# A change to a kernel

A Trainium2 kernel in raw Bass. Each change is traced through the code before it is run; then its result is given, and at the end why.

## The inputs

The reference program's inputs, by name, type and shape:

~~~text
L0_attn_a_x: float32 [4, 1024, 128]
L0_attn_a_Wqkv: float32 [384, 128]
L0_attn_a_bqkv: float32 [384]
L0_attn_a_Wo: float32 [128, 128]
L0_attn_a_bo: float32 [128]
L0_attn_b_W_in: float32 [2, 512, 128]
L0_attn_b_conv_w: float32 [2, 256, 4]
L0_attn_b_conv_b: float32 [2, 256]
L0_attn_b_W_x: float32 [2, 40, 256]
L0_attn_b_W_dt: float32 [2, 256, 8]
L0_attn_b_b_dt: float32 [2, 256]
L0_attn_b_A_log: float32 [2, 256, 16]
L0_attn_b_D: float32 [2, 256]
L0_attn_b_W_out: float32 [2, 128, 256]
L0_ffn_gate_weight: float32 [8, 128]
L0_ffn_shared_gate_up: float32 [1876, 128]
L0_ffn_shared_down: float32 [128, 938]
L0_ffn_experts_gate_up: float32 [8, 1876, 128]
L0_ffn_experts_down: float32 [8, 128, 938]
~~~

## The kernel

This version passes the check below. Parts that the changes do not touch are left out, as marked.

~~~python
from collections import namedtuple
from contextlib import ExitStack
import concourse.bass as bass
from concourse import mybir
import numpy as np
F32 = mybir.dt.float32
BF16 = mybir.dt.bfloat16
I32 = mybir.dt.int32
U32 = mybir.dt.uint32
ALU = mybir.AluOpType
ACT = mybir.ActivationFunctionType
AX = mybir.AxisListType
ds = bass.ds
P = 128
B, T, D = 4, 1024, 128
NT = B * T // P
TPB = T // P
EPS = 1e-5
H, HD = 16, 8
HG = 32 // HD
NG = H // HG
NW = P // 32
# ... lines 23 to 27 left out
E, I = 8, 938
NC = -(-I // P)
FULL = (NC - 1) * P
# ... lines 31 to 34 left out
EXPERT = GU + NC * D
CA = 4
LODGERS = 8
SLOTS = 2 * NT + E - 1
UNROLL = 4
QUARTERS = 4
BATCH = 4
# ... lines 42 to 47 stand in the diff
HALF = DI // P
STREAMS = 2
XR = 2 * NS + RANK
SEG = 512
# ... lines 52 to 59 left out
def hybrid_block_kernel(nc, a, out):
    ctx = ExitStack()
    with ctx:
# ... lines 63 to 66 left out
        X = sb("X", [P, NT * D])
# ... lines 68 to 72 left out
        row_stats = sb("row_stats", [P, NT, 6])
# ... lines 74 to 76 left out
        before = sb("before", [P, P])
# ... lines 78 to 89 left out
        x_s = X[:].rearrange("p (b k d) -> p b k d", k=TPB, d=D)
# ... lines 91 to 95 left out
        def load_expert(sp, n, done):
            sp.dma_start(experts[:, n * EXPERT:(n + 1) * EXPERT], a["experts"][:, n * EXPERT:(n + 1) * EXPERT]).then_inc(done, 16)
# ... lines 98 to 107 left out
        def lodge(columns, rows=P):
            room[0] += columns
            return spare[0:rows, room[0] - columns:room[0]]
# ... lines 111 to 113 left out
        xn = lodge(SEG)
# ... lines 115 to 123 left out
        row_summed = sem("row_summed")
        s_out = sem("s_out")
        summed = [0]
# ... lines 127 to 131 left out
        def row_sums(dve, t):
            dve.bn_stats(row_stats[:, ds(t, 1), :], X[:, ds(t * D, D)]).then_inc(row_summed, 1)
        def whole(x):
            return x
        def variances(dve, s_stats, s_var, of=whole, nth=1, done=None):
            halves, mu, var, gap = of(row_stats[:]), of(mean[:]), of(rstd[:]), of(apart[:])
            at = lambda k: halves[..., k]
            dve.wait_ge(row_summed, done or summed[0])
            dve.tensor_tensor(mu, at(1), at(4), ALU.add)
            dve.tensor_tensor(gap, at(1), at(4), ALU.subtract)
            dve.tensor_tensor(var, at(2), at(5), ALU.add).then_inc(s_stats, 1)
            dve.wait_ge(s_stats, nth * 2 - 1)
            dve.tensor_scalar(mu, mu, 0.5, None, ALU.mult)
            dve.tensor_scalar(var, var, 1.0 / D, EPS, ALU.mult, ALU.add)
            dve.scalar_tensor_tensor(gap, gap, 0.25, gap, ALU.mult, ALU.mult).then_inc(s_stats, 1)
            dve.wait_ge(s_stats, nth * 2)
            dve.tensor_tensor(var, var, gap, ALU.add).then_inc(s_var, 1)
        def inverses(dve, s_std, s_rstd, nth=1, of=whole):
            dve.wait_ge(s_std, nth)
            dve.reciprocal(of(rstd[:]), of(rstd[:])).then_inc(s_rstd, 1)
            dve.wait_ge(s_rstd, nth)
# ... lines 153 to 158 stand in the diff
        first_up_ps = edge.enter_context(nc.psum_tensor("first_up_ps", [P, 4, SEG], F32))
        first_cols = sb("first_cols", [P, SEG], scope=edge)
        first_gated = sb("first_gated", [P, NC * P], scope=edge)
        first_hT = sb("first_hT", [P, 2, NC * P], scope=edge)
# ... lines 163 to 165 left out
        GROUP = SEG // P
        FIRST_TILES = lambda x: x[:, 0:GROUP]
# ... lines 168 to 170 left out
        def ahead_up(pe, made, c, k):
            at = GU_AT + (k * (NC - 1) + c) * P
# ... lines 173 to 181 left out
        def attention():
            scope = ExitStack()
            with scope:
                def tb(name, shape, dt=F32):
                    return sb(name, shape, dt, scope)
                def ts(name):
                    spent.append(sem("at_" + name, scope))
                    return spent[-1]
# ... lines 190 to 197 left out
                bias = tb("bias", [P, D])
                xn = tb("xn", [P, 2, D])
# ... lines 200 to 214 left out
                power = tb("power", [P, NT])
# ... lines 216 to 231 left out
                s_first_centred, s_first_ln = ts("first_centred"), ts("first_ln")
# ... lines 233 to 237 left out
                def at(n, r):
                    return n * B + r
# ... lines 240 to 245 left out
                def guesses(pool, nth, of):
                    pool.wait_ge(s_var, nth)
                    pool.tensor_tensor(of(guess[:]), of(rstd[:]), of(power[:]), ALU.pow).then_inc(s_guess, 1)
                def inverted(dve, nth, of):
                    r0, g, var = of(guess[:]), of(apart[:]), of(rstd[:])
# ... lines 251 to 253 left out
                    dve.scalar_tensor_tensor(g, g, -0.5, var, ALU.mult, ALU.mult).then_inc(s_newton, 1)
                    dve.wait_ge(s_newton, 2 * nth)
                    dve.scalar_tensor_tensor(var, g, 1.5, r0, ALU.add, ALU.mult).then_inc(s_inverse, 1)
# ... lines 257 to 271 left out
                with nc.Block() as block:
# ... lines 273 to 282 left out
                    def _(pool):
                        pool.memset(power[:], -0.5).then_inc(s_zero, 1)
# ... lines 285 to 292 left out
                        def body(n, r):
# ... lines 294 to 300 left out
                            if alive(n, r + 5):
# ... lines 302 to 309 left out
                                pool.tensor_tensor(x, X[:, ds(j * D, D)], mean[:, ds(j, 1)].to_broadcast([P, D]), ALU.subtract).then_inc(s_centred, 1)
# ... lines 311 to 314 left out
                            if isinstance(n, int) and at(n, r) in FIRST_AT:
                                pool.wait_ge(s_inverse, 4)
                                for j in FIRST_AT[at(n, r)]:
                                    x = first_rows[:, j * D:(j + 1) * D]
                                    pool.tensor_tensor(x, X[:, j * D:(j + 1) * D], mean[:, j:j + 1].to_broadcast([P, D]), ALU.subtract).then_inc(s_first_centred, 1)
                                    pool.wait_ge(s_first_centred, j + 1)
                                    pool.tensor_tensor(x, x, rstd[:, j:j + 1].to_broadcast([P, D]), ALU.mult).then_inc(s_first_ln, 1)
                            if alive(n, r + 1):
# ... lines 323 to 325 left out
                                pool.tensor_tensor(sc[:, s], sc[:, s],
                                                   top[:, s, :].unsqueeze(2).to_broadcast([P, H, KW]), ALU.subtract).then_inc(s_sub, 1)
# ... lines 328 to 331 left out
                                pool.tensor_tensor(x, x, bias[:], ALU.add).then_inc(s_biased, 1)
# ... lines 333 to 340 left out
                    def _(act):
# ... lines 342 to 345 left out
                        def body(n, r):
# ... lines 347 to 370 left out
                            if alive(n, r + 3):
# ... lines 372 to 379 left out
                                act.activation(kT[:, b, 32:32 + P], qkv_ps[:, 1, :], ACT.Identity, bias=bqkv[:, 1:2]).then_inc(s_qk, 1)
                            if alive(n, r + 3):
# ... lines 382 to 384 left out
                                for odd in range(2):
                                    keys = slice(64 * odd, 64 * odd + 64)
                                    own = v[keys, b, :, 0:PAIR - 2].rearrange("p h (w o e) -> p w h o e", w=NW, o=2)[:, :, :, odd, :]
                                    ins = act.activation(own, v_ps[keys, :].rearrange("p (w h e) -> p w h e", w=NW, e=HD), ACT.Copy)
                                ins.then_inc(s_v, 1)
                                if isinstance(t, int) and t == 1:
                                    act.wait_ge(s_bias, 1)
                                    act.activation(bias[:], turn_ps[:, 0, :], ACT.Copy).then_inc(s_bias, 1)
# ... lines 393 to 409 left out
                    def _(dve):
# ... lines 411 to 426 left out
                        def add_out(t, j, ps):
# ... lines 428 to 430 left out
                            dve.tensor_tensor(x, x, summed_in(ps), ALU.add).then_inc(s_x, 1)
# ... lines 432 to 434 left out
                        def add_mask(t, s):
                            first = isinstance(t, int) and t < B
                            dve.wait_ge(s_score, t + 1)
                            wait(dve, s_exp, t - 1)
                            dve.tensor_tensor(sc[:, s].rearrange("p (g h) k -> p g h k", g=NG), score_ps[:, :, 0:HG * KW].rearrange("p g (h k) -> p g h k", h=HG),
                                              mask[:, int(first), :].unsqueeze(1).unsqueeze(1).to_broadcast([P, NG, HG, KW]), ALU.add).then_inc(s_mask, 1)
                        def tops(t, s):
                            dve.wait_ge(s_mask, t + 1)
                            wait(dve, s_sub, t - 1)
                            dve.tensor_reduce(top[:, s, :], sc[:, s], AX.X, ALU.max).then_inc(s_top, 1)
# ... lines 445 to 501 left out
                    def _(pe):
# ... lines 503 to 528 left out
                        def body(n, r):
# ... lines 530 to 543 left out
                            if alive(n, r + 3):
# ... lines 545 to 547 left out
                                pe.transpose(qkv_ps[:, 0, :], xn[:, (r + 3) % 2, :], ident[:]).then_inc(s_x_turned, 1)
# ... lines 549 to 570 left out
                            if isinstance(n, int) and at(n, r) == NEXT - 1:
                                pe.wait_ge(s_qk, NT)
                                pe.wait_ge(s_v, NT)
                                pe.wait_ge(s_first_ln, GROUP)
# ... lines 575 to 638 left out
        def ffn(n):
            scope = ExitStack()
            with scope:
                def tb(name, shape, dt=F32):
                    return sb(f"f{n}_" + name, shape, dt, scope)
                def ts(name):
                    made = sem(f"f{n}_" + name, scope)
                    if n == 0:
                        spent_ffn.append(made)
                    return made
                def pb(name, shape):
                    return inner.enter_context(nc.psum_tensor(f"f{n}_" + name, shape, F32))
                rows = tb("rows", [P, NT, D])
# ... lines 652 to 664 left out
                with inner:
                    def tb(name, shape, dt=F32):
                        return sb(f"f{n}_" + name, shape, dt, inner)
# ... lines 668 to 673 left out
                    first = passing[:, SEG + 2 * D:SEG + 2 * D + NT * E].rearrange("p (t e) -> p t e", e=E) if n else tb("first", [P, NT, E])
# ... lines 675 to 703 left out
                    A, B_, Z = slice(0, CA * P), slice(CA * P, FULL), slice(FULL, NC * P)
                    WB, WZ = FULL - CA * P, slice(FULL - CA * P, FULL - CA * P + P)
                    GATE_Z, LOW, HIGH = up_ps[0:ITAIL, 2, WZ], slice(0, ITAIL), slice(TAIL_AT, TAIL)
                    s_stats, s_var, s_std, s_rstd = ts("stats"), ts("var"), ts("std"), ts("rstd")
                    s_ln, s_logit = ts("ln"), ts("logit")
                    s_turn, s_cols = made.s_turn, made.s_cols
                    s_r, s_shift, s_rexp, s_taken, s_count, s_route = (ts(x) for x in ("r", "shift", "rexp", "taken", "count", "route"))
                    s_written, s_hot, s_inverted, s_take = ts("written"), ts("hot"), ts("inverted"), ts("take")
                    s_xin, s_tx, s_xT2 = [ts("xin0"), ts("xin1")], ts("tx"), ts("xT")
                    s_upA, s_upB, s_gA, s_gB, s_gZ, s_hA, s_hB = (ts(x) for x in ("upA", "upB", "gA", "gB", "gZ", "hA", "hB"))
                    s_weights, s_down, s_y = (ts(x) for x in ("weights", "down", "y"))
                    s_upS, s_gS, s_hS = made.s_up, made.s_gate, made.s_h
                    s_dS = ts("dS")
                    s_yS, s_tS, s_xS, s_late, s_sum = (ts(x) for x in ("yS", "tS", "xS", "late", "sum"))
                    s_home, s_g = [ts("home0"), ts("home1")], [ts(f"g{c}") for c in range(QUARTERS)]
                    GROUPS = NT // GROUP
# ... lines 720 to 726 left out
                    def lagging(beside):
                        def after(g, c):
                            k = g * NC + c - LAG
                            if k >= 0:
                                beside(*divmod(k, NC))
# ... lines 732 to 734 left out
                    def columns_of(t, many):
                        return made.cols[:, t * P:(t + many) * P] if t < GROUP else cols[:, t * P:(t + many) * P]
                    def chunk_rows(c):
                        return slice(0, P) if c < NC - 1 else HIGH
                    def shared(chunk, end, groups, after=lambda g, c: None):
                        for k, g in enumerate(groups):
                            for c in range(NC):
                                chunk(g, c, k > 0)
# ... lines 743 to 750 stand in the diff
                    def run(fori, body, before=lambda m: None):
                        def turn(m):
                            before(m)
                            for i in range(UNROLL):
# ... lines 755 to 761 left out
                    with nc.Block() as block:
                        @block.vector
                        def _(dve):
                            count = [0]
                            def own(ins):
                                count[0] += 1
                                ins.then_inc(s_r, 1)
                                dve.wait_ge(s_r, count[0])
                            def per_token(x):
                                return x.unsqueeze(2).to_broadcast([P, NT, E])
                            variances(dve, s_stats, s_var)
                            if n == 0:
                                ahead_product(dve, made, 1)
                            inverses(dve, s_std, s_rstd)
                            def normalise_rows(g):
                                for t in range(g * GROUP, (g + 1) * GROUP):
                                    ins = layernorm(dve, rows[:, t, :], t)
                                ins.then_inc(s_ln, 1)
# ... lines 780 to 785 left out
                            def shift():
                                dve.wait_ge(s_logit, 1)
                                own(dve.tensor_reduce(red[:], logits, AX.X, ALU.max))
                                dve.tensor_tensor(probs, logits, per_token(red[:]), ALU.subtract).then_inc(s_shift, 1)
                            def candidates(it, best):
                                own(dve.tensor_reduce(best[:], it[:], AX.X, ALU.max))
# ... lines 792 to 804 left out
                            def choose_second():
                                choose(second)
                                dve.tensor_tensor(taken, first[:], second[:], ALU.add).then_inc(s_taken, 1)
# ... lines 808 to 813 left out
                            def count_tiles():
                                dve.wait_ge(s_count, 1)
                                own(dve.tensor_copy(sums[:], count_ps[:, 1]))
                                for e in range(E):
                                    ins = dve.tensor_tensor_scan(upto[:, :, e], ones_tile[:], sums[:, :, e], 0.0, ALU.mult, ALU.add)
# ... lines 819 to 854 left out
                            def mark(b):
# ... lines 856 to 860 left out
                                for k in range(2):
                                    ins = dve.tensor_tensor(marked[b % 2][:, :, k * SLOTS:(k + 1) * SLOTS], in_tile[b % 2], spread_out(marks[:, k, :], SLOTS), ALU.mult)
                                ins.then_inc(s_hot, 1)
# ... lines 864 to 890 left out
                            def end(g):
                                dve.wait_ge(s_tS, g + 1)
                                dve.tensor_tensor(X[:, ds(g * SEG, SEG)], X[:, ds(g * SEG, SEG)], ta_ps[:], ALU.add).then_inc(s_xS, 1)
                            def beside(g, c):
                                if g == 0:
                                    if c + 2 < GROUPS:
                                        normalise_rows(c + 2)
                                    elif c == NC - 1:
                                        shift()
                                else:
                                    k = (g - 1) * NC + c
# ... lines 902 to 909 left out
                            dve.wait_ge(s_dS, len(EARLY_GROUPS) * NC)
# ... lines 911 to 913 left out
                            def body(t, s, i):
# ... lines 915 to 926 left out
                                if exists(t - 1):
                                    k = t - 1
                                    wait(dve, s_home[1 - s], (k - (1 - s)) * 8)
                                    dve.tensor_copy(back_to[:, 1 - s:2 - s], home_row[:, ds(k, 1)])
                                    dve.wait_ge(s_down, t)
# ... lines 932 to 937 stand in the diff
                                    if n == 0 and g is G1 and j < NT - GROUP:
                                        final.append(j)
                                    dve.wait_ge(s_g[j * QUARTERS // NT], 32)
# ... lines 941 to 961 stand in the diff
                                for j in range(NT - GROUP, NT):
                                    row_sums(dve, j)
                        @block.scalar
                        def _(act):
# ... lines 966 to 968 left out
                            deviations(act, s_var, s_std)
                            def beside(g, c):
                                if g == 0 and c + 1 < GROUPS:
                                    copy_columns(c + 1)
                                if g == 1 and c == 0:
                                    act.wait_ge(s_shift, 1)
                                    act.activation(probs, probs, ACT.Exp).then_inc(s_rexp, 1)
                            def chunk(g, c, follows):
                                if made_ahead(g, c):
                                    return
                                k = g * NC + c
                                act.wait_ge(s_upS, k + 1)
                                wait(act, s_hS, k - 1)
                                act.activation(gates[chunk_rows(c), c % 2, :], up_ps[0:P if c < NC - 1 else ITAIL, 2 * (c % 2), :], ACT.Silu).then_inc(s_gS, 1)
                                if follows and c == 0:
                                    copy_out(g - 1)
                            def copy_out(g):
                                act.wait_ge(s_dS, g * NC + NC)
# ... lines 987 to 994 left out
                            def keep_late():
                                act.wait_ge(s_route, 1)
                                act.activation(late_cols[:], cols[:, LATE_GROUPS[0] * SEG:GROUPS * SEG], ACT.Copy).then_inc(s_late, 1)
                            shared(chunk, end_early, EARLY_GROUPS, lagging(beside))
                            def body(t, s, i):
                                if exists(t):
# ... lines 1001 to 1006 left out
                                    act.wait_ge(s_upB, t + 1)
                                    act.activation(gated[:, B_], GATE_B[:, 0:WB], ACT.Silu).then_inc(s_gB, 1)
                                    act.activation(gated[HIGH, Z], GATE_Z, ACT.Silu).then_inc(s_gZ, 1)
                                    if isinstance(t, int) and t == 1:
# ... lines 1011 to 1018 stand in the diff
                            def first_silu(h):
                                act.wait_ge(s_first_conv, h + 1)
                                act.activation(first_u[:, h, :], (tb_ps, xt_ps)[h][:], ACT.Silu, bias=conv_b[:, h:h + 1])
                            def end_late(g):
                                if n == 0:
                                    act.wait_ge(s_pre, FIRST_WEIGHTS)
# ... lines 1025 to 1028 left out
                            shared(chunk, end_late, LATE_GROUPS, beside_late)
                        @block.tensor
                        def _(pe):
                            pe.wait_ge(experts_in, EXPERTS_IN)
                            def turn(g):
                                wait(pe, s_cols, g - 1)
                                pe.wait_ge(s_ln, 1 if g == 1 else g + 1)
                                for i in range(GROUP):
                                    mm = pe.transpose((ta_ps, tb_ps)[g % 2][:, i * P:(i + 1) * P], rows[:, g * GROUP + i, :], ident[:])
                                mm.then_inc(s_turn, 1)
                            def logits(g):
                                pe.wait_ge(s_cols, g + 1)
                                for t in range(g * GROUP, (g + 1) * GROUP):
# ... lines 1042 to 1049 left out
                            def beside(g, c):
# ... lines 1051 to 1054 left out
                                elif (g, c) != (1, COUNT_AFTER):
                                    b = (g - 2) * NC + c - 1 - MARK_AFTER
# ... lines 1057 to 1082 left out
                            def down(g, c):
# ... lines 1084 to 1086 left out
                                pe.wait_ge(s_hS, g * NC + (c + 1))
                                pe.matmul(y_ps[:], experts[w, DOWN_AT + c * D:DOWN_AT + (c + 1) * D], acts[c % 2][w], start=(c == 0), stop=(c == NC - 1), skip_group_check=True).then_inc(s_dS, 1)
# ... lines 1089 to 1155 left out
                            def beside_late(g, c):
                                if n == 0 and (g, c) == (LATE_GROUPS[1], 2):
                                    pe.wait_ge(s_first_ln, 1)
                                    for t in range(GROUP):
                                        mm = pe.transpose(tb_ps[:, t * P:(t + 1) * P], xn[:, t * P:(t + 1) * P], ident[:])
                                    mm.then_inc(s_first_turn, 1)
# ... lines 1162 to 1167 left out
                            def end_late(g):
                                if n == 0:
                                    pe.wait_ge(s_pads, 2)
# ... lines 1171 to 1180 left out
                        def _(sp):
# ... lines 1182 to 1187 left out
                            for c in range(QUARTERS):
                                j = slice(c * NT // QUARTERS, (c + 1) * NT // QUARTERS)
                                sp.wait_ge(s_ln, (c + 1) * GROUPS // QUARTERS)
                                sp.dma_start(tokens_out[n].rearrange("(t p) d -> p t d", p=P)[:, j, :], rows[:, j, :]).then_inc(s_written, 16)
                            for q in range(2):
                                sp.wait_ge(s_home[q], (SLOTS + 1 - q) // 2 * 16)
                            def load_taps(l, done):
                                sp.dma_start(conv_w[:, l].rearrange("p k d -> p (k d)"), a["m_taps"][:, l * TAPS * DI:(l + 1) * TAPS * DI].to_broadcast([P, TAPS * DI])).then_inc(done, 16)
                            if n == 0:
                                load_taps(0, s_pre)
                                for dst, name in first_weights:
                                    sp.dma_start(dst, a[name]).then_inc(s_pre, 16)
# ... lines 1200 to 1206 left out
                            if n == 1:
                                for c in range(QUARTERS):
                                    j = slice(c * NT // QUARTERS, (c + 1) * NT // QUARTERS)
                                    sp.wait_ge(s_sum, -(-2 * j.stop // COMBINED))
                                    if c == QUARTERS - 1:
                                        sp.wait_ge(s_xS, GROUPS)
                                    sp.dma_start(out.rearrange("(t p) d -> p t d", p=P)[:, j, :], X[:].rearrange("p (t d) -> p t d", d=D)[:, j, :]).then_inc(s_out, 16)
                                sp.wait_ge(s_out, 16 * QUARTERS)
                        @block.gpsimd
                        def _(pool):
# ... lines 1217 to 1260 left out
                            turn(SLOTS // UNROLL)
                            for t in range(SLOTS - 2, SLOTS):
                                home(t, t % 2)
                            if n == 0:
# ... lines 1265 to 1270 stand in the diff
            with scope:
                def tb(name, shape, dt=F32):
                    return sb("m_" + name, shape, dt, scope)
                def ts(name):
                    return sem("m_" + name, scope)
                C = T // SEG
                HIST = TAPS - 1
                RING, B_RING, SEEN, C_GROUP, C_RING, SCALED = 4, 2, 4, 2, 4, 2
# ... lines 1279 to 1282 left out
                TILES = SEG // P
# ... lines 1284 to 1299 left out
                across = lodge(TILES * DI).rearrange("p (i d) -> p i d", d=DI)
                b_across = lodge(TILES * NS)
                scaled = lodge(SCALED * TILES * DI).rearrange("p (r i d) -> p r i d", r=SCALED, d=DI)
                rows_out = [nc.dram_tensor(f"m_rows_{k}", (2 * NS, SEG), F32, kind="Internal").ap() for k in range(2)]
# ... lines 1304 to 1307 left out
                numbers = passing[:, SEG:SEG + 16 * GROUP].rearrange("p (k t) -> p k t", t=GROUP)
# ... lines 1309 to 1312 left out
                s_w, s_skipped, s_zero, s_halves, s_first_dt = ts("w"), ts("skipped"), ts("zeroed"), ts("halves"), ts("first_dt")
# ... lines 1314 to 1319 left out
                s_rows_out, s_b_rep, s_away, s_last, s_steps, s_shift = (ts(x) for x in ("rows_out", "b_rep", "away", "last", "steps", "shift"))
# ... lines 1321 to 1324 left out
                s_group, s_group_shift, s_group_ln = ts("group"), ts("group_shift"), ts("group_ln")
# ... lines 1326 to 1334 left out
                def tokens(s, t):
                    return (t // C * STREAMS + s) * TPB + t % C * TILES
# ... lines 1337 to 1366 left out
                nth_decay = {G: k for k, G in enumerate(decayed)}
                driven = [G for G in range(STEPS) if G % NS not in AWAY + ACROSS]
                nth_across = {G: k for k, G in enumerate(G for G in range(STEPS) if G % NS in ACROSS)}
                nth_drive = {G: k for k, G in enumerate(driven)}
# ... lines 1371 to 1377 stand in the diff
                    def _(sp):
                        for dst, name in weights:
                            sp.dma_start(dst, a[name]).then_inc(s_w, 16)
                        for used in spent_ffn:
# ... lines 1382 to 1398 left out
                    def _(pe):
                        def turn(k):
# ... lines 1401 to 1403 left out
                            for i in range(TILES):
                                mm = pe.transpose(bank[:, i * P:(i + 1) * P], xn[:, i * P:(i + 1) * P], ident[:])
# ... lines 1406 to 1437 left out
                        def subtract(V, k):
# ... lines 1439 to 1612 left out
                    def _(act):
# ... lines 1614 to 1620 left out
                        def convolved(V, h):
# ... lines 1622 to 1624 left out
                            act.activation(u(V)[:, h, :], bank, ACT.Identity, bias=conv_b[:, lh:lh + 1]).then_inc(s_read, 1)
# ... lines 1626 to 1635 left out
                        def skipped(U):
# ... lines 1637 to 1644 left out
                            for h in range(HALF):
                                ins = act.activation(y[:, h, :], u(U)[:, h, :], ACT.Copy, scale=skip[:, l * HALF + h:l * HALF + h + 1])
                            ins.then_inc(s_skipped, 1)
# ... lines 1648 to 1663 left out
                        def soft(V):
                            act.wait_ge(s_read0, nth0["dt1", V] + 1)
                            act.activation(delta_u[:, V % 2], delta_u[:, V % 2], ACT.Exp, scale=-1.0).then_inc(s_soft, 1)
                            act.wait_ge(s_soft, V * 2 - 1)
                            act.activation(delta_u[:, V % 2], delta_u[:, V % 2], ACT.Ln, bias=1.0).then_inc(s_soft, 1)
# ... lines 1669 to 1672 left out
                        def decays(G):
# ... lines 1674 to 1679 left out
                            for h in range(HALF):
# ... lines 1681 to 1683 left out
                                act.activation(PB[n % B_RING][:, h, :] if n in AWAY else dA[:, n % DECAYS, h, :], delta[:, U % 2, h, :], ACT.Exp, scale=decay[:, lhn:lhn + 1]).then_inc(s_decay, 1)
                        def columns_b(V):
                            act.wait_ge(s_side0, nth0["b", V] + 1)
                            wait(act, s_scaled, len(ACROSS) * V)
                            act.activation(b_across, SIDE0[:, 0:TILES * NS], ACT.Copy).then_inc(s_read0, 1)
# ... lines 1689 to 1693 left out
                        def scale(G):
# ... lines 1695 to 1699 left out
                            for i in range(TILES):
                                ins = act.activation(scaled[:, k % SCALED, i, :], across[:, i, :], ACT.Copy, scale=b_across[:, i * NS + n:i * NS + n + 1])
                            ins.then_inc(s_scaled, 1)
# ... lines 1703 to 1713 left out
                        def normalise(k):
                            l, s, t = lower[k]
                            act.wait_ge(s_added, k)
                            act.wait_ge(s_shift, 1)
                            for i in range(TILES):
                                j = tokens(s, t) + i
                                ins = act.activation(xn[:, i * P:(i + 1) * P], X[:, j * D:(j + 1) * D], ACT.Identity, scale=rstd[:, j:j + 1], bias=shift[:, j:j + 1])
                            ins.then_inc(s_ln, 1)
# ... lines 1722 to 1725 left out
                        def normalise_group():
                            act.wait_ge(s_group_shift, 1)
                            act.wait_ge(s_added, TURNS)
                            act.wait_ge(s_side1, nth1["turn", TURNS - 1] + 1)
                            for i in range(TILES):
                                ins = act.activation(xn[:, i * P:(i + 1) * P], X[:, i * D:(i + 1) * D], ACT.Identity, scale=numbers[:, RSTD, i:i + 1], bias=numbers[:, SHIFT, i:i + 1])
                            ins.then_inc(s_group_ln, 1)
# ... lines 1733 to 1743 left out
                        def exponential(h, done):
                            act.wait_ge(s_halves, done)
                            act.activation(delta_u[:, 0, h, :], delta_u[:, 0, h, :], ACT.Exp, scale=-1.0).then_inc(s_halves, 1)
                        def logarithm(h, done):
                            act.wait_ge(s_halves, done)
                            act.activation(delta_u[:, 0, h, :], delta_u[:, 0, h, :], ACT.Ln, bias=1.0).then_inc(s_halves, 1)
# ... lines 1750 to 1767 left out
                        for G in range(STEPS):
# ... lines 1769 to 1805 left out
                            if n in ACROSS_AT:
                                m = ACROSS_AT[n] + (NS if ACROSS_AT[n] < n else 0)
                                if U * NS + m < STEPS:
                                    scale(U * NS + m)
# ... lines 1810 to 1827 left out
                    def _(pool):
                        pool.memset(hT[:, :, 0:PAD], 0.0).then_inc(s_hT, 1)
                        def add_input(k):
# ... lines 1831 to 1833 left out
                            pool.tensor_tensor(X[:, at:at + SEG], X[:, at:at + SEG], xn[:], ALU.add).then_inc(s_added, 1)
                        def drive(G):
                            U, n = divmod(G, NS)
                            pool.wait_ge(s_dtu, U + 1)
# ... lines 1838 to 1872 stand in the diff
                        drive(AWAY[0])
                        for G in range(STEPS):
                            U, n = divmod(G, NS)
                            Q = G // C_GROUP
# ... lines 1877 to 1886 left out
                            if n == DELTA and V < N_UNITS:
                                pool.wait_ge(s_soft, V * 2)
                                pool.tensor_tensor(delta[:, V % 2], delta[:, V % 2], delta_u[:, V % 2], ALU.add).then_inc(s_dt, 1)
                            if n == DELTA_U and V < N_UNITS:
                                pool.wait_ge(s_dt, V + 1)
                                pool.tensor_tensor(delta_u[:, V % 2], delta[:, V % 2], u(V), ALU.mult).then_inc(s_dtu, 1)
# ... lines 1893 to 1899 stand in the diff
                        inverses(dve, s_std, s_rstd)
                        def normalise(k):
                            l, s, t = lower[k]
                            dve.wait_ge(s_added, k)
                            for i in range(TILES):
                                ins = layernorm(dve, xn[:, i * P:(i + 1) * P], tokens(s, t) + i)
                            ins.then_inc(s_ln, 1)
# ... lines 1907 to 1912 left out
                        def scan(G, h):
# ... lines 1914 to 1930 left out
                            dve.tensor_tensor_scan(state[:, n % RING, h, :], decay_, drive_, before_, ALU.mult, ALU.add).then_inc(s_state, 1)
# ... lines 1932 to 1935 left out
                        def add_out(W):
                            l, s, t = UNITS[W]
                            if l == NL - 1:
# ... lines 1939 to 1941 left out
                                dve.tensor_tensor(X[:, at * D:at * D + SEG], X[:, at * D:at * D + SEG], SIDE0, ALU.add).then_inc(s_read0, 1)
# ... lines 1943 to 1947 left out
                        dve.scalar_tensor_tensor(shift[:], mean[:], -1.0, rstd[:], ALU.mult, ALU.mult).then_inc(s_shift, 1)
                        dve.wait_ge(s_exp_A, 1)
                        dve.tensor_scalar(decay[:], decay[:], -1.0, None, ALU.mult).then_inc(s_neg_A, 1)
                        def first_delta(h, done, s_done):
                            dve.wait_ge(s_halves, done)
                            dve.scalar_tensor_tensor(delta[:, 0, h, :], PB[1][:, h, :], 0.0, delta_u[:, 0, h, :], ALU.max, ALU.add).then_inc(s_done, 1)
# ... lines 1954 to 2002 left out
def lay_out(v):
# ... lines 2004 to 2049 left out
    first = seen & ((p[:, None] >= 32) | (k >= 32))
# ... lines 2051 to 2062 left out
~~~

## The check

Each version is built for the chip and then run in the instruction-level simulator with its race detector on. The run must end, and the outputs must be finite and agree with the reference within bounds. A version can fail by a data race, a semaphore race, a deadlock, NaN or inf, wrong values, a read of memory that it has not written, or a refusal by the build. The simulator fills memory that was never written with NaN and refuses most reads of bytes that still belong to an earlier tile.

## Change 1, to the kernel above

~~~diff
--- before.py
+++ after.py
@@ -42,6 +42,7 @@
 LATE = 2
 COMBINED = 6
 COMBINE_AFTER = 4
+FIRST_SUMMED = 2
 MARK = 64
 TO_TILE = 1.5 * 2.0 ** 23 * P
 NL, DI, NS, TAPS, RANK = 2, 256, 16, 4, 8
@@ -153,6 +154,36 @@
         def deviations(act, s_var, s_std, nth=1, of=whole):
             act.wait_ge(s_var, nth)
             act.activation(of(rstd[:]), of(rstd[:]), ACT.Sqrt).then_inc(s_std, 1)
+        RSTD, SHIFT = 8, 9
+        def group_statistics(pool, numbers, s_step, s_shift, rows):
+            done = [0]
+            def own(ins):
+                done[0] += 1
+                ins.then_inc(s_step, 1)
+                pool.wait_ge(s_step, done[0])
+            pool.wait_ge(row_summed, rows)
+            at = lambda k: row_stats[:, 0:GROUP, k]
+            minus_half, share, eps, three_halves, low, gap, var, power, rstd_, shift_ = (numbers[:, k, :] for k in range(SHIFT + 1))
+            pool.memset(minus_half, -0.5)
+            pool.memset(share, 1.0 / D)
+            pool.memset(eps, EPS)
+            own(pool.memset(three_halves, 1.5))
+            own(pool.tensor_tensor(low, at(1), at(4), ALU.add))
+            own(pool.tensor_tensor(low, low, minus_half, ALU.mult))
+            own(pool.tensor_tensor(gap, at(1), at(4), ALU.subtract))
+            own(pool.tensor_tensor(gap, gap, minus_half, ALU.mult))
+            own(pool.tensor_tensor(gap, gap, gap, ALU.mult))
+            own(pool.tensor_tensor(var, at(2), at(5), ALU.add))
+            own(pool.tensor_tensor(var, var, share, ALU.mult))
+            own(pool.tensor_tensor(var, var, eps, ALU.add))
+            own(pool.tensor_tensor(var, var, gap, ALU.add))
+            own(pool.tensor_tensor(power, var, minus_half, ALU.pow))
+            own(pool.tensor_tensor(gap, power, power, ALU.mult))
+            own(pool.tensor_tensor(gap, gap, var, ALU.mult))
+            own(pool.tensor_tensor(gap, gap, minus_half, ALU.mult))
+            own(pool.tensor_tensor(gap, gap, three_halves, ALU.add))
+            own(pool.tensor_tensor(rstd_, power, gap, ALU.mult))
+            pool.tensor_tensor(shift_, low, rstd_, ALU.mult).then_inc(s_shift, 1)
         def layernorm(dve, dst, t):
             return dve.tensor_scalar(dst, X[:, ds(t * D, D)], mean[:, ds(t, 1)], rstd[:, ds(t, 1)], ALU.subtract, ALU.mult)
         edge = ExitStack()
@@ -743,8 +774,9 @@
                                 after(g, c)
                         end(groups[-1])
                     if n == 0:
-                        s_pre, s_pads, s_first_stats, s_first_var, s_first_std, s_first_rstd, s_first_ln, s_first_turn = (
-                            ts(x) for x in ("pre", "pads", "first_stats", "first_var", "first_std", "first_rstd", "first_ln", "first_turn"))
+                        s_pre, s_pads, s_first_stats, s_first_shift, s_first_ln, s_first_turn = (
+                            ts(x) for x in ("pre", "pads", "first_stats", "first_shift", "first_ln", "first_turn"))
+                        first_numbers = tb("first_numbers", [P, SHIFT + 1, GROUP])
                         s_first_cols, s_taps, s_first_conv = ts("first_cols"), ts("taps"), ts("first_conv")
                         FIRST_WEIGHTS = 16 * (1 + len(first_weights))
                     EARLY_GROUPS, LATE_GROUPS = range(GROUPS - LATE), range(GROUPS - LATE, GROUPS)
@@ -932,6 +964,7 @@
                                     dve.tensor_copy(yout[:, 1 - s, :], y_ps[:, 0:D]).then_inc(s_y, 1)
                             run(dve.Fori, body)
                             SHARES = [(j, g, w) for c in range(QUARTERS) for g, w in ((G0, w0), (G1, w1)) for j in range(c * NT // QUARTERS, (c + 1) * NT // QUARTERS)]
+                            unsummed = []
                             def combine(first, stop):
                                 final = []
                                 for j, g, w in SHARES[first:stop]:
@@ -941,21 +974,20 @@
                                     ins = dve.scalar_tensor_tensor(X[:, j * D:(j + 1) * D], g[:, j, :], w[:, j:j + 1], X[:, j * D:(j + 1) * D],
                                                                    ALU.mult, ALU.add)
                                 ins.then_inc(s_sum, 1)
-                                dve.wait_ge(s_sum, first // COMBINED + 1)
-                                for j in final:
-                                    row_sums(dve, j)
+                                unsummed.extend(final)
+                                if first // COMBINED == 1:
+                                    dve.wait_ge(s_sum, first // COMBINED + 1)
+                                    for j in unsummed[0:GROUP]:
+                                        row_sums(dve, j)
+                                    del unsummed[0:GROUP]
                             def beside_late(g, c):
                                 k = (g - LATE_GROUPS[0]) * NC + c - COMBINE_AFTER
                                 if 0 <= k * COMBINED < len(SHARES):
                                     combine(k * COMBINED, (k + 1) * COMBINED)
-                                if n == 0 and k == 2:
-                                    variances(dve, s_first_stats, s_first_var, FIRST_TILES, 1, summed[0] + GROUP)
-                                if n == 0 and k == 3:
-                                    inverses(dve, s_first_std, s_first_rstd, 1, FIRST_TILES)
-                                    dve.wait_ge(s_pre, FIRST_WEIGHTS)
-                                    for t in range(GROUP):
-                                        ins = layernorm(dve, xn[:, t * P:(t + 1) * P], t)
-                                    ins.then_inc(s_first_ln, 1)
+                                if (g, c) == (LATE_GROUPS[-1], NC - 1):
+                                    dve.wait_ge(s_sum, -(-len(SHARES) // COMBINED))
+                                    for j in unsummed:
+                                        row_sums(dve, j)
                             shared(chunk, end, LATE_GROUPS, beside_late)
                             if n == 0:
                                 dve.wait_ge(s_xS, GROUPS)
@@ -1011,8 +1043,12 @@
                                         keep_late()
                             run(act.Fori, body)
                             def beside_late(g, c):
-                                if n == 0 and (g, c) == (LATE_GROUPS[0], NC - 1):
-                                    deviations(act, s_first_var, s_first_std, 1, FIRST_TILES)
+                                if n == 0 and (g, c) == (LATE_GROUPS[1], 0):
+                                    act.wait_ge(s_first_shift, 1)
+                                    act.wait_ge(s_sum, FIRST_SUMMED)
+                                    for t in range(GROUP):
+                                        ins = act.activation(xn[:, t * P:(t + 1) * P], X[:, t * D:(t + 1) * D], ACT.Identity, scale=first_numbers[:, RSTD, t:t + 1], bias=first_numbers[:, SHIFT, t:t + 1])
+                                    ins.then_inc(s_first_ln, 1)
                                 if n == 0 and (g, c) == (LATE_GROUPS[1], 3):
                                     act.wait_ge(s_first_turn, 1)
                                     act.activation(scan_xT[:, 0, PAD:PAD + SEG], tb_ps[:], ACT.Copy).then_inc(s_first_cols, 1)
@@ -1265,6 +1301,7 @@
                                 pool.wait_ge(s_pre, FIRST_WEIGHTS)
                                 pool.tensor_tensor(conv_w[:, 0], conv_w[:, 0], in_wT[:, 0:DI].unsqueeze(1).to_broadcast([P, TAPS, DI]), ALU.mult).then_inc(s_pads, 1)
                                 pool.memset(scan_xT[:, :, 0:PAD], 0.0).then_inc(s_pads, 1)
+                                group_statistics(pool, first_numbers, s_first_stats, s_first_shift, summed[0] + GROUP)
                                 pool.wait_ge(s_taps, 16)
         def mamba():
             scope = ExitStack()
@@ -1371,7 +1408,6 @@
                 nth_away = {G: k for k, G in enumerate(G for G in range(STEPS) if G % NS in AWAY)}
                 kept = [(U, n) for U in range(N_UNITS) if UNITS[U][2] % C < C - 1 for n in range(0, NS, 2)]
                 nth_kept = {x: k for k, x in enumerate(kept)}
-                RSTD, SHIFT = 8, 9
                 GROUP_STATS, GROUP_LN, GROUP_TURN, GROUP_COLS, GROUP_UP = 4, 9, 10, 11, 14
                 with nc.Block() as block:
                     @block.sync
@@ -1838,35 +1874,6 @@
                             pool.wait_ge(s_b_rep, 16 * (U + 1))
                             wait(pool, s_state, (G - DECAYS + 1) * HALF)
                             pool.tensor_tensor(dA[:, n % DECAYS], delta_u[:, U % 2], b_rep[:, AWAY.index(n), :].unsqueeze(1).to_broadcast([P, HALF, SEG]), ALU.mult).then_inc(s_away, 1)
-                        def group_statistics():
-                            done = [0]
-                            def own(ins):
-                                done[0] += 1
-                                ins.then_inc(s_group, 1)
-                                pool.wait_ge(s_group, done[0])
-                            pool.wait_ge(row_summed, summed[0] + TILES)
-                            at = lambda k: row_stats[:, 0:GROUP, k]
-                            minus_half, share, eps, three_halves, low, gap, var, power, rstd_, shift_ = (numbers[:, k, :] for k in range(SHIFT + 1))
-                            pool.memset(minus_half, -0.5)
-                            pool.memset(share, 1.0 / D)
-                            pool.memset(eps, EPS)
-                            own(pool.memset(three_halves, 1.5))
-                            own(pool.tensor_tensor(low, at(1), at(4), ALU.add))
-                            own(pool.tensor_tensor(low, low, minus_half, ALU.mult))
-                            own(pool.tensor_tensor(gap, at(1), at(4), ALU.subtract))
-                            own(pool.tensor_tensor(gap, gap, minus_half, ALU.mult))
-                            own(pool.tensor_tensor(gap, gap, gap, ALU.mult))
-                            own(pool.tensor_tensor(var, at(2), at(5), ALU.add))
-                            own(pool.tensor_tensor(var, var, share, ALU.mult))
-                            own(pool.tensor_tensor(var, var, eps, ALU.add))
-                            own(pool.tensor_tensor(var, var, gap, ALU.add))
-                            own(pool.tensor_tensor(power, var, minus_half, ALU.pow))
-                            own(pool.tensor_tensor(gap, power, power, ALU.mult))
-                            own(pool.tensor_tensor(gap, gap, var, ALU.mult))
-                            own(pool.tensor_tensor(gap, gap, minus_half, ALU.mult))
-                            own(pool.tensor_tensor(gap, gap, three_halves, ALU.add))
-                            own(pool.tensor_tensor(rstd_, power, gap, ALU.mult))
-                            pool.tensor_tensor(shift_, low, rstd_, ALU.mult).then_inc(s_group_shift, 1)
                         add_input(0)
                         add_input(1)
                         pool.tensor_tensor(conv_w[:, 1], conv_w[:, 1], in_wT[:, DI:2 * DI].unsqueeze(1).to_broadcast([P, TAPS, DI]), ALU.mult).then_inc(s_hT, 1)
@@ -1893,7 +1900,7 @@
                             if n == TURN and U + 2 < TURNS:
                                 add_input(U + 2)
                             if U == N_UNITS - 1 and n == GROUP_STATS:
-                                group_statistics()
+                                group_statistics(pool, numbers, s_group, s_group_shift, summed[0] + TILES)
                     @block.vector
                     def _(dve):
                         variances(dve, s_stats, s_var)
~~~

### Trace

1. The diff, hunk by hunk:
   - Constant `FIRST_SUMMED = 2`.
   - `RSTD, SHIFT` and `group_statistics` move to kernel scope, with arguments for the numbers tile, semaphores and row count.
   - ffn 0 drops `s_first_var`, `s_first_std`, `s_first_rstd`; adds `s_first_shift` and `first_numbers` [P, 10, 4] F32.
   - `unsummed` list added.
   - `combine`: the unconditional `dve.wait_ge(s_sum, first // COMBINED + 1)` becomes conditional on `first // COMBINED == 1`; row sums are deferred.
   - DVE `beside_late` loses the first statistics, inverse and layernorm; gains a final wait and row sums at (7, 7).
   - ACT `beside_late` writes `xn` at (7, 0).
   - Pool calls `group_statistics` after the pads.
   - mamba loses its local definitions and passes arguments.

2. Names and shapes. `GROUP` = 512/128 = 4, a kernel-scope name bound before any call. `numbers[:, k, :]` for k 0..9 fits 10 rows. `first_numbers` adds 160 bytes per partition in the inner scope, and the total cannot be formed from the printed lines. Pool operands all lie in SBUF, and `ALU.pow` already runs on Pool in attention. `scale=` and `bias=` are [P, 1] F32 slices, the form `normalise_group` uses. Nothing illegal appears.

3. Writers of `first_numbers`. Rows 0..3 are memsets, with the increment on the fourth and a wait after it. Rows 4..9 are each written before they are read, with `own` between. The last write raises `s_first_shift`, for which ACT waits before reading rows 8 and 9. Sixteen increments of `s_first_stats` meet sixteen waits, all on Pool. Closed.

4. Row counts. NT = 32 and QUARTERS = 4, so SHARES holds 64 entries. In quarter c, positions 16c..16c+7 are G0 and 16c+8..16c+15 are G1. Combine 0 takes G0 j0..5. Combine 1 takes G0 j6, j7 and G1 j0..3, so `final` = [0, 1, 2, 3]. The DVE then waits for `s_sum` 2 and sums rows 0..3, taking `row_summed` to base + 4, which Pool awaits. The 24 other rows are summed at (7, 7) and the last 4 after `end`: 32 in all. Where `summed[0]` is updated is left out; the removed code used the same expression in this phase. The final wait is ceil(64/6) = 11, and combine 10 (shares 60..63) runs at (7, 6), before (7, 7). Counts agree.

5. Does ACT write `xn` too early, since `dve.wait_ge(s_pre, FIRST_WEIGHTS)` went? Pool keeps `pool.wait_ge(s_pre, FIRST_WEIGHTS)` ahead of `group_statistics`, and ACT waits for `s_first_shift` raised after it. The order survives through Pool. ACT reads X tiles 0..3 after `s_sum` 2, and combine 2 onward touches j4 and up. PE still waits `s_first_ln` 1, raised once. Closed.

6. Is there a cycle? ACT at (7, 0) needs Pool, which needs DVE at (6, 5) and the SP loads. DVE at (6, 5) needs only ACT chunks up to (6, 5), already issued. PE waits at (7, 2) for ACT at (7, 0), and ACT waits at (7, 3) for PE at (7, 2). Pool's earlier pad increments precede the new block. No cycle shows.

7. The removed wait has a second job to check. `combine` is a read-modify-write: `dve.scalar_tensor_tensor(X[j], g[j], w[j], X[j], MULT, ADD)`. Each tile is touched twice, by G0 at share s and by G1 at share s + 8. Six shares per call put the second touch one or two calls later. The old code waited on `s_sum` at the end of every call, for both n, so the second touch always found the first complete. What orders them now?

8. By hand. Share 0 (call 0, after chunk (6, 4)) writes X tile 0; share 8 (call 1, after chunk (6, 5)) reads it. The new wait sits at the end of call 1, after share 8 is issued. Shares 4 and 5 (call 0) meet 12 and 13 in call 2, behind that wait, so they are covered. Shares 6 and 7 (call 1) meet 14 and 15 in call 2, also covered. A middle trip: shares 18..21 (call 3) meet 26..29 in call 4, and no `s_sum` wait lies between. Near the end: shares 48..53 are call 8; shares 54 and 55 are call 9 and meet 62 and 63 in call 10; shares 50 and 51 meet 58 and 59 in call 9. None of these has an `s_sum` wait between.

9. Could other waits close it transitively? Between calls 0 and 1 the DVE runs chunk (6, 5), k = 53. ACT's gate for it waits `wait(act, s_hS, k - 1)`, that is 52, which chunk (6, 3) raises. That product precedes call 0, which follows chunk (6, 4). So the gate semaphore does not carry call 0's completion back. `s_g` comes from loads that do not depend on the combine. The body of the DVE chunk is left out; the printed handshakes show a two-chunk lag. Shares 0..3 and 18..21, whose second touch comes one call later, are not covered.

10. Does DVE queue order suffice? The Trainium skill on VectorE says that the drain does not make a same-engine read-after-write safe and that a dependent read needs a semaphore, although it reports one intervening op removes the measured stale read. Several ops do intervene here, so the values would probably be right on silicon. The kernel's own discipline is a semaphore wait for each such pair: `variances` waits `s_stats` twice, `inverses` waits on its own reciprocal, and `own` does so everywhere. A detector that orders accesses by semaphores has nothing for share 0 against share 8.

11. Remaining places. The deferred row sums at (7, 7) follow `s_sum` 11, so all combine writes have landed. `end(7)` writes tiles 28..31 after that wait. mamba's call passes the former values unchanged.

12. Forecast. The Pool and ACT chain holds through `s_pre`, `row_summed` and `s_first_shift`. The lost per-call wait leaves X tiles 0..3 (and others in later quarters) written and then read by DVE with no completion between, on every schedule. The first failure expected is a data race on X. The doubt is whether the intervening DVE work counts as order, or an unseen wait does.

Verdict before the run: it fails with a data race (chance of passing: 27 in 100).

### Result

The version failed with a data race.

~~~text
RaceCondition: Single-core race (core 0)
READ(X) without proper synchronization with prior op WRITE(X) which is DVE instruction #1046, but this READ is only synchronized with DVE instructions through #1044.
Prior Instruction I-3048 : DVE TensorScalarPtr wait:S[f0_g0]>=32 out=[dt.float32@X_set:[[4096, 128], [1, 128]]] in=[dt.float32@f0_rows_set:[[4096, 128], [1, 128]], dt.float32@f0_w0_set:[[32, 128], [1, 1]], dt.float32@X_set:[[4096, 128], [1, 128]]] op0=AluOpType.mult reverse0=False op1=AluOpType.add reverse1=False apply_transpose=False is_tensor_scalar_addr=False is_scalar_tensor_tensor=True is_tensor_tensor_scan=False negate_second_output=False 
Current Instruction I-3067 : DVE TensorScalarPtr wait:S[f0_g0]>=32 out=[dt.float32@X_set:[[4096, 128], [1, 128]]] in=[dt.float32@f0_cols_set:[[4096, 128], [1, 128]], dt.float32@f0_w1_set:[[32, 128], [1, 1]], dt.float32@X_set:[[4096, 128], [1, 128]]] op0=AluOpType.mult reverse0=False op1=AluOpType.add reverse1=False apply_transpose=False is_tensor_scalar_addr=False is_scalar_tensor_tensor=True is_tensor_tensor_scan=False negate_second_output=False 
~~~

## Trying a fix

Steps 7 to 10 found it: I-3048 is share 0 (`w0`, WRITE(X), DVE #1046), I-3067 is share 8 (`w1`), synchronized only through #1044. A `wait` on `s_sum` opening each `combine` orders every pair, since partners never share a call, and keeps row sums deferred.

~~~diff
--- before.py
+++ after.py
@@ -967,4 +967,5 @@
                             unsummed = []
                             def combine(first, stop):
+                                wait(dve, s_sum, first // COMBINED)
                                 final = []
                                 for j, g, w in SHARES[first:stop]:
~~~

Each call now starts after the previous call's increment, so share s is complete before share s + 8, in all quarters and both ffn layers. Call 0 asks for 0, which the helper likely skips, as it does for `k - 1`. The DVE waits only on its own earlier increments, so no cycle arises. The remaining risk is a second race hidden by the first, around `xn` now written by ACT or Pool's new tile; the printed handshakes show none. Chance of passing: 85 in 100.

The patched version passed the check.

The run confirms that an `s_sum` wait opening each `combine` cures the race, with the Pool and ACT path unchanged and no second fault shown; the patched version was not run on a chip. The deferred row sums stay. That `wait` skips a count of 0 was a guess at a left-out helper. The printed code shows no further place to mend.

## Why change 1 failed

The rule comes from the message: for the checker, DVE queue order does not complete a write before a later DVE read. Before the change, the wait for `first // COMBINED + 1` at the end of every call supplied that completion. The Trainium skill on VectorE also denies same-engine read-after-write safety, yet measured that one intervening DVE op removes the stale read. Shares 1 to 7 and the product of chunk (6, 5) intervene here, so that measurement gives no stale read to expect on a chip, but it is no guarantee of order; no chip run of this kernel is shown.

The trace in hindsight. Steps 7 and 8 decided it, and both hold. Step 6's wording that the DVE at (6, 5) "needs only ACT chunks" leaves out the printed `s_g` wait in `combine`. The absence of a cycle stands, since the patched version keeps that path and ran to its end.

Recounted: 64 shares, 11 calls, 16 `own` increments, 28 + 4 row sums, gate wait 52 at chunk 53.

Step 9 rested partly on the left-out DVE chunk body; the message settles that doubt, since synchronisation stops short of the writer. Step 12 left open whether intervening DVE work counts as order: for the checker it does not.

The pairs in later quarters, such as 18 to 21 against 26 to 29, are not in the message, which names one pair only. The patched version has a wait ahead of those too.

To carry over. When a wait at the end of a repeated call is made conditional, list what else it ordered besides the reads beside it: here, a later call's read-modify-write of the same X tile on the same engine.
